# PSUM bank reallocation: transpose and output tiles share one bank, constants move into the freed bank, and placing masks are built in one instruction

A Trainium2 kernel in raw Bass, reviewed for correctness before it was run.

## The reference

~~~python
import numpy as np
import jax
import jax.numpy as jnp
def _softmax(x, axis=-1):
    return jax.nn.softmax(x, axis=axis)
def _gelu(x):
    return jax.nn.gelu(x, approximate=True)
def _silu(x):
    return jax.nn.silu(x)
def _sigmoid(x):
    return jax.nn.sigmoid(x)
def _layernorm(x, axis=-1, eps=1e-05):
    m = jnp.mean(x, axis=axis, keepdims=True)
    v = jnp.var(x, axis=axis, keepdims=True)
    return (x - m) / jnp.sqrt(v + eps)
def _scatter_add(tgt, idx, src, axis=0):
    return tgt.at[idx].add(src)
def _segment_sum(src, seg, n):
    return jax.ops.segment_sum(src, seg, n)
kernel_name = 'mk_gnn_preln_d1_gnn_r8_08bc4e'
def setup_inputs(seed: int=0):
    np.random.seed(seed)
    _w = jnp.asarray
    def _rec_inputs():
        import jax
        import jax.numpy as jnp
        _gk = jax.random.key(seed)
        x = -0.0003713 + 1 * jax.random.normal(jax.random.fold_in(_gk, 1), (12500, 128), jnp.float32)
        _s = jax.random.randint(jax.random.fold_in(_gk, 2), (200000,), 0, 12500, jnp.int32)
        _d = jax.random.randint(jax.random.fold_in(_gk, 3), (200000,), 0, 12500, jnp.int32)
        _loop = jnp.arange(12500, dtype=jnp.int32)
        src = jnp.concatenate([_s, _d, _loop])
        dst = jnp.concatenate([_d, _s, _loop])
        _o = jnp.argsort(dst, stable=True)
        src = src[_o]
        dst = dst[_o]
        edge_attr_48 = -4.21973e-05 + 0.999841 * jax.random.normal(jax.random.fold_in(_gk, 12), (412500, 48), jnp.float32)
        return (x, src, dst, edge_attr_48)
    x, src, dst, edge_attr_48 = _rec_inputs()
    def _L0_gnn_setup():
        import jax, jax.numpy as jnp
        import numpy as np
        N_NODES = 12500
        N_EDGES = 200000
        NODE_DIM = 128
        EDGE_DIM = 48
        GLOBAL_DIM = 64
        N_GRAPHS = 64
        HIDDEN = 256
        key = jax.random.key(seed)
        ks = jax.random.split(key, 9)
        nodes = jax.random.normal(ks[0], (N_NODES, NODE_DIM), dtype=jnp.float32)
        edges = jax.random.normal(ks[1], (N_EDGES, EDGE_DIM), dtype=jnp.float32)
        edge_index = jax.random.randint(ks[2], (2, N_EDGES), 0, N_NODES, dtype=jnp.int64)
        batch = jnp.sort(jax.random.randint(ks[3], (N_NODES,), 0, N_GRAPHS, dtype=jnp.int64))
        graph_globals = jax.random.normal(ks[4], (N_GRAPHS, GLOBAL_DIM), dtype=jnp.float32)
        in_dim = NODE_DIM + EDGE_DIM + GLOBAL_DIM
        s1 = 1.0 / np.sqrt(in_dim)
        s2 = 1.0 / np.sqrt(HIDDEN)
        W1 = jax.random.uniform(ks[5], (in_dim, HIDDEN), minval=-s1, maxval=s1, dtype=jnp.float32)
        b1 = jax.random.uniform(ks[6], (HIDDEN,), minval=-s1, maxval=s1, dtype=jnp.float32)
        W2 = jax.random.uniform(ks[7], (HIDDEN, NODE_DIM), minval=-s2, maxval=s2, dtype=jnp.float32)
        b2 = jax.random.uniform(ks[8], (NODE_DIM,), minval=-s2, maxval=s2, dtype=jnp.float32)
        return {'nodes': nodes, 'edges': edges, 'edge_index': edge_index, 'batch': batch, 'graph_globals': graph_globals, 'W1': W1, 'b1': b1, 'W2': W2, 'b2': b2}
    _L0_gnn_all = _L0_gnn_setup()
    _L0_gnn_in = {k: v for k, v in _L0_gnn_all.items() if k in ('graph_globals', 'W1', 'b1', 'W2', 'b2')}
    del _L0_gnn_all
    return {'x': x, 'src': src, 'dst': dst, 'edge_attr_48': edge_attr_48, 'L0_gnn_graph_globals': _L0_gnn_in['graph_globals'], 'L0_gnn_W1': _L0_gnn_in['W1'], 'L0_gnn_b1': _L0_gnn_in['b1'], 'L0_gnn_W2': _L0_gnn_in['W2'], 'L0_gnn_b2': _L0_gnn_in['b2']}
def reference(x, src, dst, edge_attr_48, L0_gnn_graph_globals, L0_gnn_W1, L0_gnn_b1, L0_gnn_W2, L0_gnn_b2):
    import jax
    import jax.numpy as jnp
    def _L0_gnn_ref(nodes, edges, edge_index, batch, graph_globals, W1, b1, W2, b2):
        import jax, jax.numpy as jnp
        import numpy as np
        N_NODES = 12500
        N_EDGES = 200000
        NODE_DIM = 128
        EDGE_DIM = 48
        GLOBAL_DIM = 64
        N_GRAPHS = 64
        HIDDEN = 256
        recv = edge_index[1]
        agg = jax.ops.segment_sum(edges, recv, num_segments=N_NODES)
        u = graph_globals[batch]
        x = jnp.concatenate([nodes, agg, u], axis=1)
        h = jax.nn.relu(x @ W1 + b1)
        return h @ W2 + b2
    edge_index = jnp.stack([src, dst])
    batch0 = jnp.zeros((12500,), jnp.int32)
    h = jnp.maximum(_layernorm(x, axis=-1), 0.0)
    x = x + _L0_gnn_ref(h, edge_attr_48, edge_index, batch0, L0_gnn_graph_globals, L0_gnn_W1, L0_gnn_b1, L0_gnn_W2, L0_gnn_b2)
    return x
_drawn_inputs = setup_inputs
def setup_inputs(seed=0):
    import zlib
    import numpy as np
    out = dict(_drawn_inputs(seed))
    spreads = {}
    factors = {'L0_gnn_b1': 4.149}
    for name, (base, spread) in spreads.items():
        noise = np.random.default_rng([zlib.crc32(name.encode()), seed]).standard_normal(out[name].shape)
        drawn = base * np.exp(spread * noise) if base else spread * noise
        out[name] = jnp.asarray(drawn.astype(out[name].dtype))
    for name, factor in factors.items():
        out[name] = (out[name] * factor).astype(out[name].dtype)
    return out
~~~

## The kernel before

This version passed the check below.

Parts that the change does not touch are left out, as marked.

~~~python
import concourse.bass as bass
from concourse import mybir
from contextlib import ExitStack
P = 128
EDGES_PER_ROW = 7
WINDOW = 32
F_NODE, F_EDGE, F_GLOBAL, HIDDEN = 128, 48, 64, 256
QUADS = ((0, 4), (4, 4), (8, 4), (12, 4), (16, 3))
QUAD_WINDOW = ((0, 124), (100, 236), (204, 348), (0, 124), (96, 212))
PART_QUADS = ((0, 1, 2), (3, 4))
PART_GROUP = (0, 12)
PART_WINDOW = (348, 212)
GROUPS = 19
NQ = len(QUADS)
LAST_QUADS = ((0, 4), (4, 1))
LAST_GROUPS = 5
TILE = 512
NJ = TILE // P
STACK, STACK_LOW = 112, 64
EPS = 1e-5
class At:
    def __init__(self, c, i=0):
        self.c, self.i = c, i
        self.static = isinstance(i, int)
        self.value = c + 2 * i if self.static else i * 2 + c
        self.parity = c % 2
        self.third = self.value % 3 if self.static else 0
    def plus(self, n):
        return At(self.c + n, self.i)
    @property
    def turn(self):
        return self.i + self.c // 2
    def below(self, n):
        return self.static and self.value < n
class Again:
    def __init__(self, tiles, m):
        self.m, self.static, self.parity, self.third = m, False, 0, 0
        self.value = m + tiles
    def below(self, n):
        return False
def gnn_kernel(nc, x, dst, edges, graph_globals, w1, b1, w2, b2, out):
    fp32, fp32r, i32 = mybir.dt.float32, mybir.dt.float32r, mybir.dt.int32
    ALU = mybir.AluOpType
    ACT = mybir.ActivationFunctionType
    AX = mybir.AxisListType
# ... lines 46 to 58 left out
    ROW = EDGES_PER_ROW * F_EDGE
    STEP_COLS = GROUPS * EDGES_PER_ROW
# ... lines 61 to 69 left out
    with ctx:
        def sb(name, shape, dt=fp32):
            return ctx.enter_context(nc.sbuf_tensor(name, shape, dt))
        def bank(name):
            return ctx.enter_context(nc.psum_tensor(name, [P, 512], fp32))
        def sem(name):
            return ctx.enter_context(nc.semaphore(name))
# ... lines 77 to 83 left out
        rel = sb("rel", [P, blocks * P * EDGES_PER_ROW])
        ends_i = sb("ends_i", [steps, GROUPS, 2], i32)
        base_i = sb("base_i", [steps, 2], i32)
        base_f = sb("base_f", [steps, 2])
        first_f = sb("first_f", [steps, GROUPS])
        last_f = sb("last_f", [steps, GROUPS])
        first_rel = sb("first_rel", [steps, GROUPS + 1])
        last_rel = sb("last_rel", [steps, GROUPS])
        tests = sb("tests", [steps, 6, GROUPS])
        low_limit = sb("low_limit", [steps, GROUPS])
        high_limit = sb("high_limit", [steps, GROUPS])
        group_live = sb("group_live", [steps, GROUPS])
        final_node = sb("final_node", [steps, GROUPS])
        spread = sb("spread", [steps, NQ, 4, WINDOW])
        position = sb("position", [P, NQ * steps])
        step_base_i = sb("step_base_i", [1, n_bases], i32)
        step_base_f = sb("step_base_f", [1, n_bases])
        base_floor = sb("base_floor", [1, n_bases])
        step_base = sb("step_base", [1, n_bases], i32)
        step_base4 = sb("step_base4", [1, n_bases], i32)
        violation = sb("violation", [P, blocks + 1])
        worst = sb("worst", [P, 1])
        worst_all = sb("worst_all", [P, 1])
        general_flag = sb("general_flag", [1, 1], i32)
        ramp = sb("ramp", [P, WINDOW])
        node_ramp = sb("node_ramp", [P, NJ, P])
        ones = sb("ones", [P, P])
        ident = sb("ident", [P, P])
# ... lines 112 to 134 left out
        hidden = [sb(f"hidden{p}", [P, 2, TILE]) for p in range(2)]
        mlp_out = sb("mlp_out", [P, NJ, F_NODE])
        general_edges = edge_buf[1][:, 0, :]
        general_dst = edge_buf[1][:, 1, 0:STEP_COLS].bitcast(i32).rearrange("p (g r) -> p g r", r=EDGES_PER_ROW)
        general_rel = edge_buf[1][:, 2, 0:STEP_COLS]
        general_onehot = onehot[:, 0:EDGES_PER_ROW * TILE // WINDOW, :]\
            .rearrange("p (r c) w -> p r (c w)", r=EDGES_PER_ROW)
        group_bank = [bank(f"group_bank{h}") for h in range(2)]
        window_bank = [bank(f"window_bank{h}") for h in range(2)]
        turned_bank, out_bank = bank("turned_bank"), bank("out_bank")
        hidden_bank = [bank(f"hidden_bank{c}") for c in range(2)]
        dst_in = [sem(f"dst_in{b}") for b in range(blocks)]
        tables_in = sem("tables_in")
        bases_in = sem("bases_in")
        weights_in = sem("weights_in")
        edges_in = [[sem(f"edges_in{p}{q}") for q in range(NQ)] for p in range(2)]
        x_in = [sem(f"x_in{p}") for p in range(2)]
        stored = [sem(f"stored{p}") for p in range(2)]
        last_stored = sem("last_stored")
        consts_ready = sem("consts_ready")
        eps_ready = sem("eps_ready")
        ident_ready = sem("ident_ready")
        zeros_ready = sem("zeros_ready")
        ends_zeroed = sem("ends_zeroed")
        agg_zeroed = sem("agg_zeroed")
        rel_rows_ready = sem("rel_rows_ready")
        rel_turned = sem("rel_turned")
        rel_ready = sem("rel_ready")
        spread_ready = sem("spread_ready")
        position_turned = sem("position_turned")
        position_ready = sem("position_ready")
        bias_summed = sem("bias_summed")
        bias_ready = sem("bias_ready")
        setup_chain = sem("setup_chain")
        setup_scalar = sem("setup_scalar")
        onehot_ready = sem("onehot_ready")
        edges_used = sem("edges_used")
        sums_copied = [sem(f"sums_copied{h}") for h in range(2)]
        placing_ready = [sem(f"placing_ready{h}") for h in range(2)]
        window_ready = [sem(f"window_ready{h}") for h in range(2)]
        agg_added = sem("agg_added")
# ... lines 176 to 205 left out
        edge_view = edges.rearrange("e d -> (e d)")
        def quads_of(s):
            return LAST_QUADS if s.static and s.value == steps - 1 else QUADS
        def part_quads(s, h):
            if s.static and s.value == steps - 1:
                return PART_QUADS[0][:len(LAST_QUADS)] if h == 0 else ()
# ... lines 212 to 233 left out
        def _(sp):
# ... lines 235 to 252 left out
            def load_quad(s, q):
                g0, ng = quads_of(s)[q]
                if not s.below(2):
                    sp.wait_ge(edges_used, s.plus(-2).value * NQ + q + 1)
                e0 = last_edge0 if s.static and s.value == steps - 1 else s.value * step_edges
                src = edge_view[bass.ds((e0 + g0 * group_edges) * F_EDGE, ng * group_edges * F_EDGE)]
                sp.dma_start(edge_buf[s.parity][:, g0:g0 + ng, :],
                             src.rearrange("(g p d) -> p g d", g=ng, p=P)).then_inc(edges_in[s.parity][q], 16)
            def load_part(s, h):
                for q in part_quads(s, h):
                    load_quad(s, q)
            def load_x(k):
# ... lines 265 to 270 left out
                sp.dma_start(x_buf[k.parity][:, :, :], x[bass.ds(tile_node0(k), TILE), :]
                             .rearrange("(p j) f -> p j f", j=NJ)).then_inc(x_in[k.parity], 16)
            def store(k):
                sp.wait_ge(out_added, k.value + 1)
                sp.dma_start(out[bass.ds(tile_node0(k), TILE), :].rearrange("(p j) f -> p j f", j=NJ),
                             out_buf[k.parity][:, :, :]).then_inc(stored[k.parity], 16)
            def store_last(signal):
                split = fresh_row + (P - fresh_row) // 16 * 16
                for r0, r1 in ((fresh_row, split), (split, P)):
                    sp.dma_start(out[last_node0 + NJ * r0:last_node0 + NJ * r1, :]
                                 .rearrange("(p j) f -> p j f", j=NJ),
                                 out_buf[0][r0:r1, :, :]).then_inc(signal, 16)
            load_dst(0)
            load_part(At(0), 0)
# ... lines 285 to 320 left out
            with sp.If(flag > 0):
# ... lines 322 to 332 left out
                def tile(k):
                    load_x(k)
                    if isinstance(k.m, int):
                        sp.wait_ge(out_added, k.value + 1)
                        store_last(stored[0])
                    else:
                        store(k)
                general_tiles(sp, tile)
                sp.wait_ge(stored[0], 16 * (tiles // 2 + tiles + 1))
        @block.gpsimd
        def _(pool):
            pool.memset(ones[:, :], 1.0).then_inc(ident_ready, 1)
            pool.wait_ge(ident_ready, 1)
            pool.affine_select(out=ident[:, :], in_=ones[:, :], compare_op=ALU.is_equal, fill=0.0,
                               base=0, pattern=[[-1, P]], channel_multiplier=1).then_inc(ident_ready, 1)
            pool.memset(ends_i[:, :, :], 0).then_inc(ends_zeroed, 1)
            pool.memset(eps_col[:, :], EPS).then_inc(eps_ready, 1)
            pool.iota(ramp[:, :], [[1, WINDOW]], base=0, channel_multiplier=0,
                      allow_small_or_imprecise_dtypes=True).then_inc(consts_ready, 1)
            pool.iota(node_ramp[:, :, :], [[1, NJ], [NJ, P]], base=0, channel_multiplier=0,
                      allow_small_or_imprecise_dtypes=True).then_inc(consts_ready, 1)
            pool.memset(first_rel[:, GROUPS:], 0.0).then_inc(consts_ready, 1)
            pool.iota(final_node[:, 0:PART_GROUP[1]], [[0, PART_GROUP[1]]], base=-TILE, channel_multiplier=TILE,
                      allow_small_or_imprecise_dtypes=True).then_inc(consts_ready, 1)
            pool.iota(final_node[:, PART_GROUP[1]:], [[0, GROUPS - PART_GROUP[1]]], base=0, channel_multiplier=TILE,
                      allow_small_or_imprecise_dtypes=True).then_inc(consts_ready, 1)
            pool.iota(base_floor[:, :].rearrange("o (s h) -> o s h", h=2), [[TILE, steps], [TILE, 2]], base=-TILE,
                      channel_multiplier=0, allow_small_or_imprecise_dtypes=True).then_inc(consts_ready, 1)
            pool.affine_select(out=group_live[:, :], in_=ones[0:steps, 0:GROUPS], compare_op=ALU.is_ge, fill=0.0,
                               base=n_groups - 1, pattern=[[-1, GROUPS]], channel_multiplier=-GROUPS)\
                .then_inc(consts_ready, 1)
            for (g0, ng), (low, high) in zip(QUADS, QUAD_WINDOW):
                pool.memset(low_limit[:, g0:g0 + ng], float(low)).then_inc(consts_ready, 1)
                pool.memset(high_limit[:, g0:g0 + ng], float(high - 1)).then_inc(consts_ready, 1)
            pool.memset(violation[:, :], 0.0).then_inc(consts_ready, 1)
            pool.dma_start(step_base_i[0:1, 0:2 * full_steps], bass.AP(
                tensor=dst.tensor, offset=0,
# ... lines 370 to 390 left out
            def add_out(k):
                pool.wait_ge(out_copied, k.value + 1)
                pool.wait_ge(xb_ready, k.value + 1)
                if isinstance(k, Again):
                    pool.wait_ge(stored[0], (k.m + tiles // 2) * 16)
                elif not k.below(2):
                    pool.wait_ge(stored[k.parity], k.turn * 16)
                pool.tensor_tensor(out_buf[k.parity][:, :, :], mlp_out[:, :, :], xb_buf[k.third][:, :, :],
                                   ALU.add).then_inc(out_added, 1)
# ... lines 400 to 417 left out
        def _(act):
# ... lines 419 to 427 left out
            def copy_sums(s, h):
                quads = part_quads(s, h)
                act.wait_ge(edges_used, s.value * NQ + quads[-1] + 1)
                if s.value > 0:
                    act.wait_ge(window_ready[h], s.value)
# ... lines 433 to 436 left out
                for n0, n1, rows in pieces:
                    act.activation(group_sums[h][0:rows, n0:n1, :],
                                   group_bank[h][0:rows, n0 * F_EDGE:n1 * F_EDGE]
                                   .rearrange("p (q f) -> p q f", f=F_EDGE), ACT.Copy).then_inc(sums_copied[h], 1)
            def deviate(k):
                act.wait_ge(moments_ready, k.value * NJ + NJ)
# ... lines 443 to 452 left out
            def copy_turned(k):
# ... lines 454 to 456 left out
                elif not k.below(2):
                    act.wait_ge(hidden_ready, 2 * k.value - 2)
                act.activation(normed_t[k.parity][:, :], turned_bank[:, :], ACT.Copy).then_inc(turned_copied, 1)
            def tile_high(k):
                if isinstance(k, Again):
                    act.wait_ge(general_added, 2 * tiles + 1)
                    act.wait_ge(hidden_ready, k.value * 2)
                else:
                    act.wait_ge(agg_added, min(2 * k.value + 3, all_adds))
                    if not k.below(2):
                        act.wait_ge(hidden_ready, 2 * k.value - 2)
                act.activation(tile_sums[k.parity][0:F_EDGE, :].rearrange("f (j p) -> f j p", j=NJ),
                               agg[:, :, bass.ds(tile_strip(k), P)], ACT.Copy).then_inc(tile_high_ready, 1)
            def relu_hidden(k):
                if isinstance(k, Again):
# ... lines 472 to 478 left out
            def copy_out(k):
# ... lines 480 to 482 left out
                act.activation(mlp_out[:, :, :].rearrange("p j f -> p (j f)"), out_bank[:, :], ACT.Copy)\
                   .then_inc(out_copied, 1)
            ends = [[group_edges, GROUPS], [group_edges - 1, 2]]
            act.wait_ge(ends_zeroed, 1)
            act.dma_start(ends_i[0:full_steps, :, :], bass.AP(
# ... lines 488 to 490 left out
                ap=[[1, 1], [group_edges, LAST_GROUPS], [group_edges - 1, 2]])).then_inc(tables_in, 16)
            act.wait_ge(eps_ready, 1)
            act.activation(deviation[:, 0:1], eps_col[:, :], ACT.Sqrt).then_inc(setup_scalar, 1)
            act.wait_ge(setup_scalar, 1)
            copy_rel(0)
            act.wait_ge(zeros_ready, 1)
            act.activation(agg[:, 3, :], zeros[:, 0:1].to_broadcast([F_EDGE, strip]), ACT.Copy)\
               .then_inc(agg_zeroed, 1)
            act.wait_ge(position_turned, 1)
            act.activation(position[:, :], out_bank[:, 0:NQ * steps], ACT.Copy).then_inc(position_ready, 1)
            copy_rel(1)
            act.wait_ge(weights_in, 8 * 16)
            act.wait_ge(stacks_zeroed, 3)
            act.activation(w1_high[:, :], w1_edge[:, :], ACT.Copy).then_inc(w1_high_ready, 1)
            act.wait_ge(bias_summed, 1)
            for c in range(2):
                act.activation(hidden_bias[:, c:c + 1], out_bank[:, c:c + 1], ACT.Identity,
                               bias=b1_col[:, c:c + 1]).then_inc(bias_ready, 1)
            act.wait_ge(bias_ready, 2)
# ... lines 510 to 551 left out
        def _(dve):
            chain = [0]
            def link(ins):
                chain[0] += 1
                ins.then_inc(setup_chain, 1)
                dve.wait_ge(setup_chain, chain[0])
            def relative(b):
# ... lines 559 to 563 left out
                dve.tensor_scalar(rel_rows[0:rows, b % 2, :], dst_rows[0:rows, b, 0:group_edges],
                                  dst_rows[0:rows, b, 0:1], None, ALU.subtract).then_inc(rel_rows_ready, 1)
            def check_sorted(b):
                rows = min(P, n_groups - b * P)
                link(dve.tensor_tensor_reduce(
                    out=rel_rows[0:rows, 0, :], in0=dst_rows[0:rows, b, 0:group_edges],
                    in1=dst_rows[0:rows, b, 1:], scale=1.0, scalar=-1.0, op0=ALU.subtract, op1=ALU.max,
                    accum_out=violation[0:rows, b:b + 1]))
            def tables():
                dve.wait_ge(tables_in, 2 * 16)
                for h in range(2):
                    link(dve.tensor_scalar(base_i[:, h:h + 1], ends_i[:, PART_GROUP[h]:PART_GROUP[h] + 1, 0], -NJ,
                                           None, ALU.bitwise_and))
                link(dve.tensor_copy(base_f[:, :], base_i[:, :]))
                link(dve.tensor_copy(first_f[:, :], ends_i[:, :, 0]))
                link(dve.tensor_copy(last_f[:, :], ends_i[:, :, 1]))
                for h, (g0, g1) in enumerate(((0, PART_GROUP[1]), (PART_GROUP[1], GROUPS))):
                    link(dve.tensor_scalar(first_rel[:, g0:g1], first_f[:, g0:g1], base_f[:, h:h + 1], None,
                                           ALU.subtract))
                    link(dve.tensor_scalar(last_rel[:, g0:g1], last_f[:, g0:g1], base_f[:, h:h + 1], None,
                                           ALU.subtract))
                padded = first_rel[:, :].unsqueeze(2).to_broadcast([steps, 4 * NQ, WINDOW])
                steps_ramp = ramp[0:steps, :].unsqueeze(1).to_broadcast([steps, 4 * NQ, WINDOW])
                dve.tensor_tensor(spread[:, :, :, :].rearrange("s q j w -> s (q j) w"), padded, steps_ramp,
                                  ALU.add).then_inc(spread_ready, 1)
            def step_bases():
                dve.wait_ge(bases_in, 3 * 16)
                link(dve.tensor_tensor(step_base_f[:, :], step_base_i[:, :], base_floor[:, :], ALU.max))
                link(dve.tensor_scalar(step_base[:, :], step_base_f[:, :], 0.0, float(nodes - 1), ALU.max, ALU.min))
                link(dve.tensor_scalar(step_base4[:, :], step_base[:, :], 2, None, ALU.arith_shift_right))
            def check_windows():
                link(dve.tensor_tensor(tests[:, 0, :], last_rel[:, :], first_rel[:, 0:GROUPS], ALU.subtract))
                link(dve.tensor_scalar(tests[:, 0, :], tests[:, 0, :], float(1 - WINDOW), None, ALU.add))
                link(dve.tensor_tensor(tests[:, 1, :], low_limit[:, :], first_rel[:, 0:GROUPS], ALU.subtract))
                link(dve.tensor_tensor(tests[:, 2, :], last_rel[:, :], high_limit[:, :], ALU.subtract))
                link(dve.tensor_tensor(tests[:, 3, :], final_node[:, :], first_f[:, :], ALU.subtract))
                link(dve.tensor_scalar(tests[:, 4, :], last_f[:, :], float(1 - nodes), None, ALU.add))
                link(dve.tensor_scalar(tests[:, 5, :], first_f[:, :], -1.0, None, ALU.mult))
                link(dve.tensor_tensor(tests[:, :, :], tests[:, :, :],
                                       group_live[:, :].unsqueeze(1).to_broadcast([steps, 6, GROUPS]), ALU.mult))
                link(dve.tensor_reduce(violation[0:steps, blocks:], tests[:, :, :].rearrange("s a g -> s (a g)"),
                                       AX.X, ALU.max))
                dve.tensor_reduce(worst[:, :], violation[:, :], AX.X, ALU.max).then_inc(worst_ready, 1)
            def make_onehot(s, q):
                if s.value >= steps or q >= len(quads_of(s)):
                    return
                g0, ng = quads_of(s)[q]
                if s.value > 0:
                    dve.wait_ge(edges_used, (s.value - 1) * NQ + q + 1)
                cols, c0 = ng * EDGES_PER_ROW, g0 * EDGES_PER_ROW
                r0 = s.value * STEP_COLS + c0
                dve.tensor_tensor(
                    onehot[:, c0:c0 + cols, :],
                    rel[:, r0:r0 + cols].unsqueeze(2).to_broadcast([P, cols, WINDOW]),
                    ramp[:, :].unsqueeze(1).to_broadcast([P, cols, WINDOW]),
                    ALU.is_equal).then_inc(onehot_ready, 1)
            def make_placing(s, h):
                if s.value == 0:
                    dve.wait_ge(position_ready, 1)
                else:
                    dve.wait_ge(window_ready[h], s.value)
                for n, q in enumerate(part_quads(s, h)):
                    low, high = QUAD_WINDOW[q]
                    rows = quads_of(s)[q][1] * WINDOW
                    dve.tensor_scalar(placing[h][0:rows, n, :, 0:(high - low) // NJ],
                                       node_ramp[0:rows, :, low // NJ:high // NJ],
                                       position[0:rows, q * steps + s.value:q * steps + s.value + 1], None,
                                       ALU.is_equal).then_inc(placing_ready[h], 1)
            def add_window(s, h):
                width = PART_WINDOW[h] // NJ
                n = 2 * s.value + h
                base = dve.value_load(step_base4[0:1, n:n + 1], min_val=0, max_val=(nodes - 1) // NJ)
                place = agg[:, :, bass.ds(base, width)]
                dve.wait_ge(window_ready[h], s.value + 1)
                if n > 0:
                    dve.wait_ge(agg_added, n)
                dve.tensor_tensor(place, place, window_bank[h][0:F_EDGE, :]
                                  .rearrange("f (j i) -> f j i", j=NJ)[:, :, 0:width], ALU.add)\
                    .then_inc(agg_added, 1)
            def moments(k):
                dve.wait_ge(*x_landed(k))
                if not k.below(1):
                    dve.wait_ge(shift_ready, k.value)
                for j in range(NJ):
                    dve.bn_stats(bn6[:, j, :], x_buf[k.parity][:, j, :]).then_inc(moments_halfway, 1)
            def join_moments(k):
                if k.static:
# ... lines 651 to 653 left out
            def invert(k):
                dve.wait_ge(deviation_ready, k.value + 1)
                if not k.below(1):
                    dve.wait_ge(normed, k.value)
                dve.reciprocal(inverse[:, :], deviation[:, :]).then_inc(inverse_ready, 1)
                dve.wait_ge(inverse_ready, k.value + 1)
                dve.scalar_tensor_tensor(out=shift[:, :], in0=mean_var[:, :, 0], scalar=-1.0, in1=inverse[:, :],
                                         op0=ALU.mult, op1=ALU.mult).then_inc(shift_ready, 1)
            def tile_low(k):
                dve.wait_ge(tile_high_ready, k.value + 1)
                dve.tensor_tensor(tile_sums[k.parity][STACK_LOW:STACK_LOW + F_EDGE, :]
                                  .rearrange("f (j p) -> f j p", j=NJ),
                                  agg[:, :, bass.ds(tile_strip(k), P)],
                                  tile_sums[k.parity][0:F_EDGE, :].bitcast(fp32)
                                  .rearrange("f (j p) -> f j p", j=NJ), ALU.subtract).then_inc(tile_low_ready, 1)
            relative(0)
            dve.memset(agg[:, 0, :], 0.0).then_inc(agg_zeroed, 1)
            dve.wait_ge(consts_ready, 2 * NQ + 8)
            tables()
            dve.wait_ge(rel_ready, 2)
            for q in range(NQ):
                make_onehot(At(0), q)
            relative(1)
            step_bases()
            dve.wait_ge(w1_high_ready, 1)
            dve.tensor_tensor(w1_low[:, :], w1_edge[:, :], w1_high[:, :].bitcast(fp32), ALU.subtract)\
               .then_inc(w1_split, 1)
            dve.wait_ge(agg_zeroed, 4)
# ... lines 682 to 710 left out
            second, last = At(tiles - 2), At(tiles - 1)
            moments(last)
            add_window(At(full_steps - 1), 0)
            join_moments(last)
            make_placing(At(steps - 1), 0)
            tile_low(At(tiles - 3))
            invert(last)
            add_window(At(full_steps - 1), 1)
            add_window(At(steps - 1), 0)
            tile_low(second)
            tile_low(last)
            dve.wait_ge(worst_shared, 1)
            dve.tensor_scalar(general_flag[:, :], worst_all[0:1, :], 0.0, None, ALU.is_gt).then_inc(flag_ready, 1)
            dve.wait_ge(out_ready, tiles)
            dve.wait_ge(xb_ready, tiles)
            dve.wait_ge(stored[last.parity], last.turn * 16)
            dve.tensor_tensor(out_buf[last.parity][:, :, :], turned_bank[:, :].rearrange("p (j f) -> p j f", j=NJ),
                              xb_buf[last.third][:, :, :], ALU.add).then_inc(last_added, 1)
            dve.wait_ge(flag_ready, 1)
            flag = dve.value_load(general_flag[0:1, 0:1], min_val=0, max_val=1)
            with dve.If(flag > 0):
                dve.sem_inc(general_staged, 1)
                dve.sem_inc(general_added, 1)
                for p in range(2):
                    dve.wait_ge(stored[p], 16 * (tiles // 2))
                dve.wait_ge(last_stored, 32)
                dve.sem_inc(out_copied, 1)
                dve.sem_inc(out_added, 1)
                def chunk(b, n, group0, ng):
                    cols = ng * EDGES_PER_ROW
                    dve.wait_ge(general_dst_in, n * 16 + 16)
                    dve.wait_ge(general_staged, group0 * 2 + 1)
# ... lines 743 to 752 left out
                    with dve.Fori(0, ng) as g:
# ... lines 754 to 759 left out
                        dve.tensor_tensor(
# ... lines 761 to 764 left out
                            .to_broadcast([P, EDGES_PER_ROW, TILE]),
                            ALU.is_equal).then_inc(general_staged, 1)
                with dve.Fori(0, tiles) as b:
                    with dve.Fori(0, full_steps) as c:
# ... lines 769 to 786 left out
        def _(pe):
# ... lines 788 to 799 left out
            def sum_quad(s, q):
# ... lines 801 to 804 left out
                pe.wait_ge(edges_in[p][q], s.turn * 16 + 16)
                pe.wait_ge(onehot_ready, s.value * NQ + q + 1)
                if n == 0 and not s.below(1):
                    pe.wait_ge(sums_copied[h], s.value * (h + 1))
                for r in range(EDGES_PER_ROW):
                    for j in range(ng):
                        done = pe.matmul(
                            group_bank[h][WINDOW * j:WINDOW * (j + 1), n * F_EDGE:(n + 1) * F_EDGE],
                            onehot[:, (g0 + j) * EDGES_PER_ROW + r, :],
                            edge_buf[p][:, g0 + j, r * F_EDGE:(r + 1) * F_EDGE],
                            start=(r == 0), stop=(r == EDGES_PER_ROW - 1))
                done.then_inc(edges_used, 1)
            def sum_part(s, h, clock=0):
                for q in part_quads(s, h):
                    sum_quad(s, q)
                    keep_clock(clock, turned_bank)
            def place(s, h):
                quads = part_quads(s, h)
                last = s.static and s.value == steps - 1
                pe.wait_ge(sums_copied[h], s.value + 2 if last else s.plus(1).value * (h + 1))
                pe.wait_ge(placing_ready[h], s.value * len(PART_QUADS[h]) + len(quads))
                if not s.below(1):
                    pe.wait_ge(agg_added, s.value * 2 + h - 1)
                bank = window_bank[h][0:F_EDGE, :].rearrange("f (j i) -> f j i", j=NJ)
                for n, q in enumerate(quads):
                    low, high = QUAD_WINDOW[q]
                    rows = quads_of(s)[q][1] * WINDOW
                    done = pe.matmul(bank[:, :, low // NJ:high // NJ], group_sums[h][0:rows, n, :],
                                     placing[h][0:rows, n, :, 0:(high - low) // NJ],
                                     start=(n == 0), stop=(n == len(quads) - 1), skip_group_check=True)
                done.then_inc(window_ready[h], 1)
            def turn_x(k):
                pe.wait_ge(normed, k.value + 1)
                if not k.below(1):
                    pe.wait_ge(turned_copied, k.value)
                for j in range(NJ):
                    done = pe.transpose(turned_bank[:, j * P:(j + 1) * P], normed_x[:, j, :], ident[:, :])
                done.then_inc(x_turned, 1)
            def first_layer(k):
                pe.wait_ge(turned_copied, k.value + 1)
                if k.below(1):
                    pe.wait_ge(rel_ready, 2 * blocks)
                for c in range(2):
                    if not k.below(1):
                        pe.wait_ge(hidden_copied, k.value * 2 + c - 1)
                    pe.matmul(hidden_bank[c][:, :], w1_node[:, c * P:(c + 1) * P], normed_t[k.parity][:, :],
                              start=True, stop=False)
                    if c == 0:
                        pe.wait_ge(tile_low_ready, k.value + 1)
                    pe.matmul(hidden_bank[c][:, :], w1_high[:, c * P:(c + 1) * P], tile_sums[k.parity][:, :],
                              start=False, stop=False)
                    pe.matmul(hidden_bank[c][:, :], w1_low[:, c * P:(c + 1) * P], tile_sums[k.parity][:, :],
                              start=False, stop=True).then_inc(hidden_ready, 1)
            def second_layer(k, to_bank=out_bank):
                pe.wait_ge(hidden_copied, k.value * 2 + 2)
                if to_bank is out_bank and not k.below(1):
                    pe.wait_ge(out_copied, k.value)
                for j in range(NJ):
                    for c in range(2):
                        done = pe.matmul(to_bank[:, j * P:(j + 1) * P], hidden[k.parity][:, c, j * P:(j + 1) * P],
                                         w2_sb[:, c, :], start=(c == 0), stop=(c == 1))
                done.then_inc(out_ready, 1)
            def turn_places():
                pe.wait_ge(spread_ready, 1)
                for q in range(NQ):
                    done = pe.transpose(out_bank[:, q * steps:(q + 1) * steps],
                                        spread[:, q, :, :].rearrange("s j w -> s (j w)"), ident[0:steps, 0:steps])
                done.then_inc(position_turned, 1)
            def sum_bias():
                pe.wait_ge(position_ready, 1)
                pe.wait_ge(weights_in, 8 * 16)
                for c in range(2):
                    done = pe.matmul(out_bank[:, c:c + 1], w1_global[:, c * P:(c + 1) * P], global_col[:, :],
                                     start=True, stop=True)
                done.then_inc(bias_summed, 1)
            def keep_clock(n, bank):
                ones16 = ones[:, :].bitcast(mybir.dt.bfloat16)
                for _ in range(n):
                    pe.matmul(bank[:, 0:2 * P], ones16[:, 0:P], ones16[:, :], start=True, stop=True)
            def step(s):
                sum_part(s, 0, clock=5 if s.below(1) else 0)
                if s.below(2):
                    turn_rel(s.value + 2)
                if s.below(1):
                    pe.wait_ge(w1_split, 1)
                else:
                    place(s.plus(-1), 1)
                    turn_x(s.plus(-1))
                if not s.below(2):
                    first_layer(s.plus(-2))
                sum_part(s, 1, clock=5 if s.below(1) else 0)
                place(s, 0)
                if not s.below(2):
                    second_layer(s.plus(-2))
            pe.wait_ge(ident_ready, 2)
            keep_clock(14, turned_bank)
            turn_rel(0)
            turn_places()
            turn_rel(1)
            sum_bias()
            keep_clock(8, turned_bank)
            for s in range(4):
                step(At(s))
            with pe.Fori(2, full_steps // 2) as i:
                step(At(0, i))
                step(At(1, i))
            final, second, last = At(steps - 1), At(tiles - 2), At(tiles - 1)
            place(At(full_steps - 1), 1)
            turn_x(second)
            first_layer(At(tiles - 3))
            sum_part(final, 0)
            turn_x(last)
            place(final, 0)
            second_layer(At(tiles - 3))
            first_layer(second)
            first_layer(last)
            second_layer(second)
            second_layer(last, turned_bank)
            pe.wait_ge(flag_ready, 1)
            flag = pe.value_load(general_flag[0:1, 0:1], min_val=0, max_val=1)
            with pe.If(flag > 0):
                pe.wait_ge(zeros_ready, 1)
                pe.sem_inc(general_used, 1)
                bank_g = window_bank[0][0:F_EDGE, :]
                def chunk(group0, ng):
                    with pe.Fori(0, ng) as g:
                        n = group0 + g
# ... lines 932 to 949 left out
_INS = ["x", "dst", "edge_attr_48", "L0_gnn_graph_globals", "L0_gnn_W1", "L0_gnn_b1", "L0_gnn_W2", "L0_gnn_b2"]
def kernel(**inputs):
# ... lines 952 to 957 left out
    for name in _INS:
        a = _np.ascontiguousarray(inputs[name])
        arrays[f"in_{name}"] = a
        args.append(nc.dram_tensor(f"in_{name}", a.shape, _mybir.dt.from_np(a.dtype), kind="ExternalInput").ap())
    shape = arrays["in_x"].shape
    args.append(nc.dram_tensor("out_0", shape, _mybir.dt.from_np(_np.dtype("float32")), kind="ExternalOutput").ap())
# ... lines 964 to 966 left out
~~~

## The change

The change frees a PSUM bank by letting the transposed activations and the second-layer output share `out_bank`, with extra waits on `out_copied` and `turned_copied` between the two uses. The freed bank, `const_bank`, holds the 32-wide ramp and the turned positions, so the one-hot and placing compares take one operand from PSUM instead of SBUF. Positions are made relative to each quad's window, so one broadcast `tensor_tensor` builds all placing masks of a part in place of one `tensor_scalar` per quad. Clock-keeping matmuls move to `window_bank[0]`, and the last tile's output goes to `group_bank[0]`.

~~~diff
--- before.py
+++ after.py
@@ -9,8 +9,9 @@
 QUAD_WINDOW = ((0, 124), (100, 236), (204, 348), (0, 124), (96, 212))
 PART_QUADS = ((0, 1, 2), (3, 4))
 PART_GROUP = (0, 12)
 PART_WINDOW = (348, 212)
+PLACE_WIDTH = (36, 31)
 GROUPS = 19
 NQ = len(QUADS)
 LAST_QUADS = ((0, 4), (4, 1))
 LAST_GROUPS = 5
@@ -94,9 +95,9 @@
         high_limit = sb("high_limit", [steps, GROUPS])
         group_live = sb("group_live", [steps, GROUPS])
         final_node = sb("final_node", [steps, GROUPS])
         spread = sb("spread", [steps, NQ, 4, WINDOW])
-        position = sb("position", [P, NQ * steps])
+        place_rel = sb("place_rel", [steps, GROUPS + 1])
         step_base_i = sb("step_base_i", [1, n_bases], i32)
         step_base_f = sb("step_base_f", [1, n_bases])
         base_floor = sb("base_floor", [1, n_bases])
         step_base = sb("step_base", [1, n_bases], i32)
@@ -140,9 +141,13 @@
         general_onehot = onehot[:, 0:EDGES_PER_ROW * TILE // WINDOW, :]\
             .rearrange("p (r c) w -> p r (c w)", r=EDGES_PER_ROW)
         group_bank = [bank(f"group_bank{h}") for h in range(2)]
         window_bank = [bank(f"window_bank{h}") for h in range(2)]
-        turned_bank, out_bank = bank("turned_bank"), bank("out_bank")
+        out_bank = bank("out_bank")
+        turned_bank = out_bank
+        const_bank = bank("const_bank")
+        ramp_const = const_bank[:, 0:WINDOW]
+        position_const = const_bank[:, WINDOW:WINDOW + NQ * steps].rearrange("p (q s) -> p q s", s=steps)
         hidden_bank = [bank(f"hidden_bank{c}") for c in range(2)]
         dst_in = [sem(f"dst_in{b}") for b in range(blocks)]
         tables_in = sem("tables_in")
         bases_in = sem("bases_in")
@@ -162,8 +167,9 @@
         rel_ready = sem("rel_ready")
         spread_ready = sem("spread_ready")
         position_turned = sem("position_turned")
         position_ready = sem("position_ready")
+        ramp_ready = sem("ramp_ready")
         bias_summed = sem("bias_summed")
         bias_ready = sem("bias_ready")
         setup_chain = sem("setup_chain")
         setup_scalar = sem("setup_scalar")
@@ -350,9 +356,9 @@
             pool.iota(ramp[:, :], [[1, WINDOW]], base=0, channel_multiplier=0,
                       allow_small_or_imprecise_dtypes=True).then_inc(consts_ready, 1)
             pool.iota(node_ramp[:, :, :], [[1, NJ], [NJ, P]], base=0, channel_multiplier=0,
                       allow_small_or_imprecise_dtypes=True).then_inc(consts_ready, 1)
-            pool.memset(first_rel[:, GROUPS:], 0.0).then_inc(consts_ready, 1)
+            pool.memset(place_rel[:, GROUPS:], 0.0).then_inc(consts_ready, 1)
             pool.iota(final_node[:, 0:PART_GROUP[1]], [[0, PART_GROUP[1]]], base=-TILE, channel_multiplier=TILE,
                       allow_small_or_imprecise_dtypes=True).then_inc(consts_ready, 1)
             pool.iota(final_node[:, PART_GROUP[1]:], [[0, GROUPS - PART_GROUP[1]]], base=0, channel_multiplier=TILE,
                       allow_small_or_imprecise_dtypes=True).then_inc(consts_ready, 1)
@@ -496,9 +502,9 @@
             act.wait_ge(zeros_ready, 1)
             act.activation(agg[:, 3, :], zeros[:, 0:1].to_broadcast([F_EDGE, strip]), ACT.Copy)\
                .then_inc(agg_zeroed, 1)
             act.wait_ge(position_turned, 1)
-            act.activation(position[:, :], out_bank[:, 0:NQ * steps], ACT.Copy).then_inc(position_ready, 1)
+            act.activation(position_const.rearrange("p q s -> p (q s)"), out_bank[:, 0:NQ * steps], ACT.Copy).then_inc(position_ready, 1)
             copy_rel(1)
             act.wait_ge(weights_in, 8 * 16)
             act.wait_ge(stacks_zeroed, 3)
             act.activation(w1_high[:, :], w1_edge[:, :], ACT.Copy).then_inc(w1_high_ready, 1)
@@ -581,9 +587,10 @@
                     link(dve.tensor_scalar(first_rel[:, g0:g1], first_f[:, g0:g1], base_f[:, h:h + 1], None,
                                            ALU.subtract))
                     link(dve.tensor_scalar(last_rel[:, g0:g1], last_f[:, g0:g1], base_f[:, h:h + 1], None,
                                            ALU.subtract))
-                padded = first_rel[:, :].unsqueeze(2).to_broadcast([steps, 4 * NQ, WINDOW])
+                link(dve.tensor_tensor(place_rel[:, 0:GROUPS], first_rel[:, 0:GROUPS], low_limit[:, :], ALU.subtract))
+                padded = place_rel[:, :].unsqueeze(2).to_broadcast([steps, 4 * NQ, WINDOW])
                 steps_ramp = ramp[0:steps, :].unsqueeze(1).to_broadcast([steps, 4 * NQ, WINDOW])
                 dve.tensor_tensor(spread[:, :, :, :].rearrange("s q j w -> s (q j) w"), padded, steps_ramp,
                                   ALU.add).then_inc(spread_ready, 1)
             def step_bases():
@@ -614,22 +621,21 @@
                 r0 = s.value * STEP_COLS + c0
                 dve.tensor_tensor(
                     onehot[:, c0:c0 + cols, :],
                     rel[:, r0:r0 + cols].unsqueeze(2).to_broadcast([P, cols, WINDOW]),
-                    ramp[:, :].unsqueeze(1).to_broadcast([P, cols, WINDOW]),
+                    ramp_const.unsqueeze(1).to_broadcast([P, cols, WINDOW]),
                     ALU.is_equal).then_inc(onehot_ready, 1)
             def make_placing(s, h):
                 if s.value == 0:
                     dve.wait_ge(position_ready, 1)
                 else:
                     dve.wait_ge(window_ready[h], s.value)
-                for n, q in enumerate(part_quads(s, h)):
-                    low, high = QUAD_WINDOW[q]
-                    rows = quads_of(s)[q][1] * WINDOW
-                    dve.tensor_scalar(placing[h][0:rows, n, :, 0:(high - low) // NJ],
-                                       node_ramp[0:rows, :, low // NJ:high // NJ],
-                                       position[0:rows, q * steps + s.value:q * steps + s.value + 1], None,
-                                       ALU.is_equal).then_inc(placing_ready[h], 1)
+                q0, nq, width = PART_QUADS[h][0], len(part_quads(s, h)), PLACE_WIDTH[h]
+                dve.tensor_tensor(placing[h][:, 0:nq, :, 0:width],
+                                  node_ramp[:, :, 0:width].unsqueeze(1).to_broadcast([P, nq, NJ, width]),
+                                  position_const[:, q0:q0 + nq, s.value:s.value + 1].unsqueeze(3)
+                                  .to_broadcast([P, nq, NJ, width]),
+                                  ALU.is_equal).then_inc(placing_ready[h], 1)
             def add_window(s, h):
                 width = PART_WINDOW[h] // NJ
                 n = 2 * s.value + h
                 base = dve.value_load(step_base4[0:1, n:n + 1], min_val=0, max_val=(nodes - 1) // NJ)
@@ -665,8 +671,11 @@
                                   .rearrange("f (j p) -> f j p", j=NJ),
                                   agg[:, :, bass.ds(tile_strip(k), P)],
                                   tile_sums[k.parity][0:F_EDGE, :].bitcast(fp32)
                                   .rearrange("f (j p) -> f j p", j=NJ), ALU.subtract).then_inc(tile_low_ready, 1)
+            dve.wait_ge(consts_ready, 2 * NQ + 8)
+            dve.tensor_copy(ramp_const, ramp[:, :]).then_inc(ramp_ready, 1)
+            dve.wait_ge(ramp_ready, 1)
             relative(0)
             dve.memset(agg[:, 0, :], 0.0).then_inc(agg_zeroed, 1)
             dve.wait_ge(consts_ready, 2 * NQ + 8)
             tables()
@@ -723,9 +732,9 @@
             dve.tensor_scalar(general_flag[:, :], worst_all[0:1, :], 0.0, None, ALU.is_gt).then_inc(flag_ready, 1)
             dve.wait_ge(out_ready, tiles)
             dve.wait_ge(xb_ready, tiles)
             dve.wait_ge(stored[last.parity], last.turn * 16)
-            dve.tensor_tensor(out_buf[last.parity][:, :, :], turned_bank[:, :].rearrange("p (j f) -> p j f", j=NJ),
+            dve.tensor_tensor(out_buf[last.parity][:, :, :], group_bank[0][:, :].rearrange("p (j f) -> p j f", j=NJ),
                               xb_buf[last.third][:, :, :], ALU.add).then_inc(last_added, 1)
             dve.wait_ge(flag_ready, 1)
             flag = dve.value_load(general_flag[0:1, 0:1], min_val=0, max_val=1)
             with dve.If(flag > 0):
@@ -816,14 +825,14 @@
                 done.then_inc(edges_used, 1)
             def sum_part(s, h, clock=0):
                 for q in part_quads(s, h):
                     sum_quad(s, q)
-                    keep_clock(clock, turned_bank)
+                    keep_clock(clock, window_bank[0])
             def place(s, h):
                 quads = part_quads(s, h)
                 last = s.static and s.value == steps - 1
                 pe.wait_ge(sums_copied[h], s.value + 2 if last else s.plus(1).value * (h + 1))
-                pe.wait_ge(placing_ready[h], s.value * len(PART_QUADS[h]) + len(quads))
+                pe.wait_ge(placing_ready[h], s.value + 1)
                 if not s.below(1):
                     pe.wait_ge(agg_added, s.value * 2 + h - 1)
                 bank = window_bank[h][0:F_EDGE, :].rearrange("f (j i) -> f j i", j=NJ)
                 for n, q in enumerate(quads):
@@ -834,8 +843,12 @@
                                      start=(n == 0), stop=(n == len(quads) - 1), skip_group_check=True)
                 done.then_inc(window_ready[h], 1)
             def turn_x(k):
                 pe.wait_ge(normed, k.value + 1)
+                if isinstance(k, Again):
+                    pe.wait_ge(out_copied, k.value)
+                elif not k.below(2):
+                    pe.wait_ge(out_copied, min(k.value, tiles - 2) - 1 if k.static else k.value - 1)
                 if not k.below(1):
                     pe.wait_ge(turned_copied, k.value)
                 for j in range(NJ):
                     done = pe.transpose(turned_bank[:, j * P:(j + 1) * P], normed_x[:, j, :], ident[:, :])
@@ -858,8 +871,11 @@
             def second_layer(k, to_bank=out_bank):
                 pe.wait_ge(hidden_copied, k.value * 2 + 2)
                 if to_bank is out_bank and not k.below(1):
                     pe.wait_ge(out_copied, k.value)
+                if to_bank is out_bank and not isinstance(k, Again):
+                    ahead = 3 if k.static and k.value == tiles - 3 else 2
+                    pe.wait_ge(turned_copied, k.plus(ahead).value)
                 for j in range(NJ):
                     for c in range(2):
                         done = pe.matmul(to_bank[:, j * P:(j + 1) * P], hidden[k.parity][:, c, j * P:(j + 1) * P],
                                          w2_sb[:, c, :], start=(c == 0), stop=(c == 1))
@@ -896,14 +912,14 @@
                 place(s, 0)
                 if not s.below(2):
                     second_layer(s.plus(-2))
             pe.wait_ge(ident_ready, 2)
-            keep_clock(14, turned_bank)
+            keep_clock(14, window_bank[0])
             turn_rel(0)
             turn_places()
             turn_rel(1)
             sum_bias()
-            keep_clock(8, turned_bank)
+            keep_clock(8, window_bank[0])
             for s in range(4):
                 step(At(s))
             with pe.Fori(2, full_steps // 2) as i:
                 step(At(0, i))
@@ -918,9 +934,9 @@
             second_layer(At(tiles - 3))
             first_layer(second)
             first_layer(last)
             second_layer(second)
-            second_layer(last, turned_bank)
+            second_layer(last, group_bank[0])
             pe.wait_ge(flag_ready, 1)
             flag = pe.value_load(general_flag[0:1, 0:1], min_val=0, max_val=1)
             with pe.If(flag > 0):
                 pe.wait_ge(zeros_ready, 1)
~~~

## The check

The check is the build for the chip, then a run in the instruction-level simulator with its race detector on. The run must end, and the outputs must be finite and agree with the reference within bounds. The ways it can end:

A. it passes
B. a data race: two accesses to the same memory (SBUF, PSUM or DRAM) that nothing orders, a PSUM bank conflict among them
C. a semaphore race: a wait that different increments can meet, or an increment or clear that is not ordered with a wait and can change what the wait sees
D. deadlock or hang: instructions wait on each other for ever, whether the build finds the cycle, the simulator stops, or the run times out
E. NaN or inf turns up in an output or on the way
F. wrong values: finite, but they differ from the reference by more than the check allows
G. a read of memory that was never written or still holds another tile's data, or an access out of bounds
H. the build refuses the kernel: no space, an operand or instruction that the hardware rules do not allow, or a check of the builder such as low-precision accumulation
I. the chip stops the program with an error

## The review, before the run

Sizes: 412500 edges give 461 groups, `full_steps` = 24, `steps` = 25, `tiles` = 25 and four rel blocks. `const_bank` uses 32 + 125 = 157 of 512 columns. The kernel still has eight banks.

**Shared `out_bank`, PE against ACT.**
- `turn_x(k)` follows `second_layer(k-2)` on PE and waits for `out_copied` >= k-1, which is the right count.
- `second_layer(k)` follows `turn_x(k+1)` and waits for `turned_copied` >= k+2.
- In the tail, `turn_x(23)` and `turn_x(24)` both wait for 22. `second_layer(22)` waits for 25 because `turn_x(last)` precedes it, and `second_layer(23)` also waits for 25. All are reachable if ACT copies in the natural order. That order is not shown, so some deadlock risk remains.
- `turn_x(0)` has no bank wait, but `normed` depends on `deviate(0)`. That appears on ACT only after `act.wait_ge(bias_ready, 2)`, so the bias read of `out_bank` is finished.

**Other banks.**
- `keep_clock` on `window_bank[0]` runs only before `place(0, 0)`, on the same engine, and `start` clears the bits. Safe.
- `second_layer(last, group_bank[0])` follows `place(final, 0)`, which waited for `sums_copied[0]` >= 26. DVE reads the bank after `out_ready` >= 25. Safe.

**Counts.**
- `consts_ready` is 8 + 10 = 18, matching `2 * NQ + 8`. The pool memsets and iotas do not depend on DVE, so the earlier wait cannot hang.
- `placing_ready[h]` now rises once per step, and `place` waits for `s.value + 1`. Safe.

**Values and shapes.**
- The old test was j + 4(i + low/4) == pos. The new one is j + 4i == pos - low. Every low is a multiple of 4, so the two are equal.
- Widths 31, 34, 36 and 31, 29 fit `PLACE_WIDTH` (36, 31).
- Column 19 of `place_rel` is zeroed by Pool. Column 19 of `first_rel` is no longer read.
- Extra mask rows are finite, and `place` slices `0:rows`.
- - Each DVE compare has only one PSUM tensor input and at most three free dimensions.

**`const_bank`, ACT against DVE: the least trusted place.** Two engines touch this bank during setup.
- DVE writes `ramp_const` first. That write is ordered before ACT through `ramp_ready`, `spread_ready` and `position_turned`.
- DVE next ends `tables()` with `spread_ready`, passes `dve.wait_ge(rel_ready, 2)` and runs `make_onehot(At(0), q)` five times. Each call reads `ramp_const` on all 128 partitions.
- ACT runs `copy_rel(0)`, then the `agg` fill, then `act.wait_ge(position_turned, 1)`, and then writes `position_const` in the same bank on the same partitions.
- `rel_ready` reaches 2 after `copy_rel(0)`, since `2 * blocks` is the total. That is before the position write, so it does not put the write ahead of the one-hots.
- `position_turned` needs only `spread_ready`, which fires before the one-hots. It does not put the write behind them.
- DVE waits for `position_ready` only in `make_placing(At(0), h)`, after these reads.

The columns are disjoint (0-31 and 32-156), but the bank and quadrants are the same. The Trainium skill's PSUM page states that any two engines on one bank and quadrant collide, even at disjoint columns.

The overlap is also likely in time. The five one-hots cover 133 * 32 = 4256 elements, about 4.4 µs at 0.96 GHz. Five small transposes and a 125-column copy fall inside that, even after the `agg` fill. Previously ramp and position were separate SBUF tensors, so no such order was needed. A wait on `position_ready` before the first one-hot would close it.

Chances: A 10%, B 76%, C 1%, D 6%, E 1%, F 2%, G 1%, H 2%, I 1%.

Forecast: B

## The result

The version failed with a data race.

~~~text
PsumBankConflict: PSUM bank conflict (core 0): Activation WRITE(const_bank) and the earlier DVE READ(const_bank) both use PSUM bank 5, partitions 0-31, and nothing orders them: the earlier instruction is DVE instruction #19 and engine Activation is only synchronized with DVE instructions through #14. Two engines may not access one 2048-byte PSUM bank within the same 32-partition quadrant at the same time, reads included and whether or not their bytes overlap (here partitions 0-127 on DVE and 0-127 on Activation): the bank is one single-ported RAM per partition and the hardware does not arbitrate. On trn2 the NEFF runs to completion and NRT reports TRAINIUM_NC_ERROR_TYPE_PSUM_COLLISION (NRT_EXEC_COMPLETED_WITH_ERR, code 1004), a colliding read can return corrupted data and a colliding Activation or DVE write is mostly dropped; measured for every pairing of a PE write, an Activation read or write and a DVE read or write in one block, clean across quadrants and across banks. Order the two with a semaphore wait, or put them on different banks. (neuron-cc's scheduler fences such pairs, in a pass concourse does not run; Tile serializes the accesses to each PSUM bank.)
Prior Instruction I-1624 : DVE TensorTensor out=[dt.float32@onehot_set+3584:[[4256, 128], [1, 672]]] in=[dt.float32@rel_set+112:[[3584, 128], [1, 21], [0, 32]], dt.float32@const_bank_set:[[512, 128], [0, 21], [1, 32]]] op=AluOpType.is_equal  update:S[onehot_ready]++1
Current Instruction I-775 : ACT Activation wait:S[position_turned]>=1 out=[dt.float32@const_bank_set+32:[[512, 128], [1, 125]]] in=[dt.float32@out_bank_set:[[512, 128], [1, 125]], 0, 1, 0] func=ActivationFunctionType.Copy  update:S[position_ready]++1
~~~

## The repair

A later version passed the same check. Against the failing version:

~~~diff
--- before.py
+++ after.py
@@ -496,20 +496,18 @@
                 tensor=dst.tensor, offset=last_edge0,
                 ap=[[1, 1], [group_edges, LAST_GROUPS], [group_edges - 1, 2]])).then_inc(tables_in, 16)
             act.wait_ge(eps_ready, 1)
             act.activation(deviation[:, 0:1], eps_col[:, :], ACT.Sqrt).then_inc(setup_scalar, 1)
             act.wait_ge(setup_scalar, 1)
             copy_rel(0)
             act.wait_ge(zeros_ready, 1)
             act.activation(agg[:, 3, :], zeros[:, 0:1].to_broadcast([F_EDGE, strip]), ACT.Copy)\
                .then_inc(agg_zeroed, 1)
-            act.wait_ge(position_turned, 1)
-            act.activation(position_const.rearrange("p q s -> p (q s)"), out_bank[:, 0:NQ * steps], ACT.Copy).then_inc(position_ready, 1)
             copy_rel(1)
             act.wait_ge(weights_in, 8 * 16)
             act.wait_ge(stacks_zeroed, 3)
             act.activation(w1_high[:, :], w1_edge[:, :], ACT.Copy).then_inc(w1_high_ready, 1)
             act.wait_ge(bias_summed, 1)
             for c in range(2):
                 act.activation(hidden_bias[:, c:c + 1], out_bank[:, c:c + 1], ACT.Identity,
                                bias=b1_col[:, c:c + 1]).then_inc(bias_ready, 1)
             act.wait_ge(bias_ready, 2)
@@ -676,18 +674,21 @@
             dve.tensor_copy(ramp_const, ramp[:, :]).then_inc(ramp_ready, 1)
             dve.wait_ge(ramp_ready, 1)
             relative(0)
             dve.memset(agg[:, 0, :], 0.0).then_inc(agg_zeroed, 1)
             dve.wait_ge(consts_ready, 2 * NQ + 8)
             tables()
             dve.wait_ge(rel_ready, 2)
             for q in range(NQ):
                 make_onehot(At(0), q)
+            dve.wait_ge(position_turned, 1)
+            dve.tensor_copy(position_const.rearrange("p q s -> p (q s)"), out_bank[:, 0:NQ * steps])\
+               .then_inc(position_ready, 1)
             relative(1)
             step_bases()
             dve.wait_ge(w1_high_ready, 1)
             dve.tensor_tensor(w1_low[:, :], w1_edge[:, :], w1_high[:, :].bitcast(fp32), ALU.subtract)\
                .then_inc(w1_split, 1)
             dve.wait_ge(agg_zeroed, 4)
             for s in range(full_steps):
                 n = At(s + 1)
                 if s >= 1:
~~~

## Which parts matter

Each of these was run through the same check:

- only the part of the repair at lines 505 to 506 (from `act.wait_ge(position_turned, 1)`) of the failing version: deadlocked ("DeadlockException: Deadlock detected! / simulate(): machine quiescent with 9 timeline(s) still parked — deadlock: /   core 0 I-1636: parked on SemWait { wait: SyncWait { sync_type: semaphore, id: 140, ant_name: Some("edges_used"), wait_mode: sem_ge_imm, wait_value: Some(1), wait_reg: None }, receive_overhead_ns: 7 }")
- only the part of the repair at lines 685 to 685 (from `relative(1)`) of the failing version: failed with a data race ("PsumBankConflict: PSUM bank conflict (core 0): Activation READ(out_bank) and the earlier DVE READ(out_bank) both use PSUM bank 4, partitions 0-31, and nothing orders them: the earlier instruction is DVE instruction #20 and engine Activation is only synchronized with DVE instructions through #14. Two engines may not access one 2048-byte PSUM bank within the same 32-partition quadrant at the same time, reads included and whether or not their bytes overlap (here partitions 0-127 on DVE and 0-127 on Activation): the bank is one single-ported RAM per partitio")

## Why

The fault is the new PSUM bank `const_bank`, where, during setup, nothing orders ACT's write against DVE's step 0 reads. DVE reads its first 32 columns in the one-hots, through `ramp_const.unsqueeze(1).to_broadcast([P, cols, WINDOW])`. ACT writes its next 125 columns with `act.activation(position_const.rearrange("p q s -> p (q s)"), out_bank[:, 0:NQ * steps], ACT.Copy)`. Before the change, `ramp` and `position` were separate SBUF tensors, so this pair needed no order.

The tool names both sides. The DVE instruction writes `onehot_set+3584` from `rel_set+112`. 3584 / 32 is column 112, which is 16 * 7, and 21 columns are 3 * 7. So it is quad 4 of step 0, the fifth `make_onehot(At(0), q)`. The ACT instruction waits only for `position_turned` >= 1 and writes at column 32.

DVE code order is: ramp copy, `relative(0)`, memset, `tables()` ending in `spread_ready`, the wait on `rel_ready`, then five one-hots. PE's `turn_places()` waits for `spread_ready` and then raises `position_turned`. So ACT's wait reaches back only to the spread instruction.

A count from the shown DVE lines gives 1 + 1 + 1 + 11 = 14 up to and including that instruction, if the omitted lines of `relative` issue none. The one-hots are then #15 to #19. This matches "only synchronized with DVE instructions through #14" and the earlier instruction being #19. The columns are disjoint, but the rule is per bank and quadrant.

The repair has two halves, and the runs show that neither passes alone.
- **Adding the copy on DVE** after the one-hots (`dve.wait_ge(position_turned, 1)` and `dve.tensor_copy(position_const...`). With only this half, ACT still copies too. The tool reports ACT READ(out_bank) against DVE READ(out_bank), the DVE side being #20, the new copy. The ACT write to `const_bank` is also still in that code.
- **Removing the ACT copy and its wait.** With only this half, no shown line increments `position_ready`. In PE code order, `sum_bias()` and its `pe.wait_ge(position_ready, 1)` come before every `step`, whose `sum_quad` increments `edges_used`. PE therefore never reaches those increments, which fits the parked wait for `edges_used` >= 1. By the shown arithmetic that waiter could be `make_onehot(At(1), 0)` on DVE or `load_quad(At(2), 0)` on SP; the message does not say which.

Together they put every shown `const_bank` access on one engine, in program order: ramp copy, step 0's one-hots, position copy, then the placings and the later one-hots. The DVE read of `out_bank` is also ordered. It follows PE's transposes through `position_turned`, and PE's bias matmuls follow it through `position_ready`. ACT's later bias read waits for `bias_summed`. This removes the conflict itself; it does not merely hide it from the checker.

The sharing of `out_bank` between transpose and output, `PLACE_WIDTH`, `place_rel`, the `placing_ready` counts, the `keep_clock` bank and `group_bank[0]` for the last tile are untouched by the repair. The repaired version passes with them.

A smaller change would keep the copy on ACT and put `dve.wait_ge(position_ready, 1)` before the first one-hot (not run). It would delay the one-hots behind ACT's copy. The evidence does not settle how far the two accesses overlap in time.

## On a chip

Yes, if the two accesses overlap in time: the Trainium skill's PSUM page says two engines on one bank and quadrant raise a collision (status 1004) even at disjoint columns, colliding reads mostly return wrong data, and a write that collided only with a read landed intact. Here ACT's write would meet DVE's reads, so step 0's one-hots are what could be spoiled. Whether this kernel's timing makes them overlap on a chip was not run.

## The review in hindsight

The review was right. The deciding step was to ask what `position_turned` stands for: it "needs only `spread_ready`, which fires before the one-hots. It does not put the write behind them." Together with the bank-and-quadrant rule for disjoint columns, that gave the exact pair that the tool later named.

Two supports were weaker than they read. That `rel_ready` reaches 2 after `copy_rel(0)` was inferred from the total `2 * blocks`, because the body of `copy_rel` is left out; the reported race agrees with it. The 4.4 µs overlap estimate was not needed, since the tool objects to the missing order itself.

The proposed cure, a wait on `position_ready` before the first one-hot, differs from the repair that passed and was not run.

## What to carry to other kernels

When constants move from SBUF into a shared PSUM bank, list every engine that touches the bank and order each cross-engine pair that shares a 32-partition quadrant, reads included, even where the columns are disjoint. For each wait, find the last instruction on the other engine that it really covers; a signal raised before a group of reads does not order a write behind those reads. Moving all accesses of the bank to one engine removes the cross-engine pairs on that bank, but same-engine reads of freshly written data still need their waits and the source bank's accesses must be checked again. Move the copy and its semaphore increment together: here one half alone deadlocked and the other half raced on the source bank.
